# A change to a kernel

A Trainium2 kernel in raw Bass. Each change is traced through the code before it is run; then its result is given, and at the end why.

## The inputs

From the reference program:

~~~python
kernel_name = 'mk_xattn_ffn_d1_seqx_r8_7ddd89'
~~~

The reference program's inputs, by name, type and shape:

~~~text
x: float32 [64, 64, 256]
ctx_1024: float32 [64, 64, 128]
L0_xattn_Wq: float32 [256, 256]
L0_xattn_bq: float32 [256]
L0_xattn_Wk: float32 [128, 256]
L0_xattn_bk: float32 [256]
L0_xattn_Wv: float32 [128, 256]
L0_xattn_bv: float32 [256]
L0_xattn_Wkv_dca: float32 [128, 512]
L0_xattn_bkv_dca: float32 [512]
L0_xattn_qn_w: float32 [16]
L0_xattn_qn_b: float32 [16]
L0_xattn_kn_w: float32 [16]
L0_xattn_kn_b: float32 [16]
L0_xattn_kn_dca_w: float32 [16]
L0_xattn_kn_dca_b: float32 [16]
L0_xattn_Wo: float32 [256, 256]
L0_xattn_bo: float32 [256]
L0_ffn_router_weight: float32 [16, 256]
L0_ffn_e_bias: float32 [16]
L0_ffn_w_up: float32 [16, 256, 128]
L0_ffn_w_down: float32 [16, 128, 256]
L0_ffn_shared_up: float32 [256, 512]
L0_ffn_shared_down: float32 [512, 256]
~~~

## The kernel

This version passes the check below. Parts that the changes do not touch are left out, as marked.

~~~python
import math
from contextlib import ExitStack
import concourse.bass as bass
from concourse import mybir
F32 = mybir.dt.float32
I32 = mybir.dt.int32
ALU = mybir.AluOpType
ACT = mybir.ActivationFunctionType
AX = mybir.AxisListType
P = 128
NB, SQ, D = 64, 64, 256
SK, KD = 64, 128
DCA = 16
SM = SK - DCA
H = 16
HD = D // H
# ... lines 17 to 19 left out
E, MI, SI = 16, 128, 512
# ... lines 21 to 39 left out
DT = PAIRS // 8
# ... lines 41 to 57 left out
class Chain:
    def __init__(self, eng, sem, per_step, step):
        self.eng, self.sem, self.per, self.n = eng, sem, per_step, 0
        self.base = step * per_step
    def done(self, ins):
        self.n += 1
        ins.then_inc(self.sem, 1)
        return self.n
    def need(self, k):
        self.eng.wait_ge(self.sem, self.base + k)
    def link(self, ins):
        self.need(self.done(ins))
    def end(self):
        assert self.n == self.per, (self.n, self.per)
def xattn_moe(nc, x, ctx, Wq, bq, Wk, bk, Wv, bv, Wkvd, bkvd, qn_w, qn_b, kn_w, kn_b, kd_w, kd_b, Wo, bo,
              router, e_bias, w_up, w_down, sh_up, sh_down, out):
    stack = ExitStack()
    with stack:
        def sb(name, shape, dt=F32):
            return stack.enter_context(nc.sbuf_tensor(name, shape, dt))
        def sem(name):
            return stack.enter_context(nc.semaphore(name))
        ps = stack.enter_context(nc.psum_tensor("ps", [P, 8, 512], F32))
        bank = [ps[:, n, :] for n in range(8)]
# ... lines 82 to 89 left out
        ones = sb("ones", [P, P])
# ... lines 91 to 96 left out
        wkv_sb = sb("wkv_sb", [P, 2 * D])
        wkvd_sb = sb("wkvd_sb", [P, 2 * D])
        wo_sb = sb("wo_sb", [P, KC, D])
        bq_sb = sb("bq_sb", [P, D])
# ... lines 101 to 115 left out
        log_seed = sb("log_seed", [P, 1])
        newton = sb("newton", [P, 68])
# ... lines 118 to 180 left out
        rst_d = sbl("rst_d", [P, 4, 2 * DT * H])
# ... lines 182 to 191 left out
        k_d = XN2[:, 0:2 * DT, :]
        sq_d = XN2[:, 2 * DT:4 * DT, :]
        kn_d = XN2[:, 4 * DT:6 * DT, :].rearrange("p (t b) d -> p t b d", b=2)
        wkv_heads = wkv_sb[:, :].rearrange("p (h t d) -> p t h d", t=2, d=HD)
        key_bias = bkv_sb[:, :].rearrange("p (h t d) -> p t h d", t=2, d=HD)[:, 0, :, :]
# ... lines 197 to 201 left out
        er = [wkv_sb[:, :], wkvd_sb[:, :]]
# ... lines 203 to 207 left out
        gath = [kdT[:, 16 * n:16 * n + 16, :, :].rearrange("p (k j t) s d -> p k j (t s d)", k=2, j=GT) for n in range(2)]
        gath += [XN2[:, 4 * UNROLL + 4 * n:4 * UNROLL + 4 * n + 4, :].rearrange("p (k j) d -> p k j d", k=2)
# ... lines 210 to 216 stand in the diff
        s_w1 = sem("shared_weights_loaded")
        s_w2 = sem("ffn_weights_loaded")
        s_zero = sem("slots_zeroed")
        s_const = sem("constants_ready")
# ... lines 221 to 229 left out
        s_ch = sem("setup_chain")
# ... lines 231 to 245 left out
        s_xT = sem("xT_ready")
# ... lines 247 to 252 left out
        s_sqk = sem("k_squares_ready")
        s_sqq = sem("q_squares_ready")
# ... lines 255 to 258 left out
        s_kbd = sem("k_main_blocks_ready")
# ... lines 260 to 288 left out
        d_k = sem("dca_k_ready")
        d_v = sem("dca_v_ready")
        d_sq = sem("dca_squares_ready")
# ... lines 292 to 297 stand in the diff
        s_iota = sem("tile_numbers_ready")
        s_xTc = [sem(f"xT_chunk_loaded{j}") for j in range(2)]
# ... lines 300 to 331 left out
        def heads_of(w):
            return w.rearrange("p (h d) -> p h d", h=H)
        def row1(v):
# ... lines 335 to 346 stand in the diff
        def head_var_count(g):
            return N_HV_SETUP * min(g + 1, 2) + N_HV * max(g - 1, 0)
        def active(g):
            return 0 <= g < GROUPS
        def tile_experts(eng, i):
            experts = eng.value_load(experts_i[0:1, i:i + 1])
# ... lines 353 to 359 stand in the diff
                return bank[0]
# ... lines 361 to 367 left out
        rank_ps = [[b[:, 0:TT * E], b[:, TT * E:2 * TT * E]] for b in (bank[0], ffn_bank[3])]
        block = stack.enter_context(nc.Block())
        @block.sync
        def _(sp):
# ... lines 372 to 376 left out
            def load_y(g):
                if g >= 2:
# ... lines 379 to 388 stand in the diff
                             ctx[8 * u:8 * u + 8, SM:SK, :].rearrange("n k d -> k n d")).then_inc(d_in, 16)
            load_x(1)
            for i, v in enumerate((qn_w, qn_b, kn_w, kn_b, kd_w, kd_b)):
                sp.dma_start(ln_in[i:i + 1, :].rearrange("a (r d) -> a r d", d=HD),
                             row1(v).unsqueeze(1).to_broadcast([1, P // HD, HD])).then_inc(s_wl, 16)
            for c, v in enumerate((bk, bv)):
# ... lines 395 to 403 left out
            def place_dca(g):
                if g == 0:
                    sp.wait_ge(s_vz, N_VZ)
                if g < 2:
                    sp.wait_ge(d_v, 2 * DT)
# ... lines 409 to 419 left out
            def zero_slots(part, g):
                n = SLOT_TILES // GROUPS // 2
                row = P * n * (2 * g + part)
                sp.dma_start(slot_x[row:row + P * n, :].rearrange("(t p) d -> p t d", p=P),
                             zeros[:, :].unsqueeze(1).to_broadcast([P, n, D])).then_inc(s_zero, 16)
# ... lines 425 to 451 left out
            def load_shared(n):
                if n < 2 * KC:
                    k, cols = n // 2, slice(SI // 2 * (n % 2), SI // 2 * (n % 2 + 1))
                    sp.dma_start(su_sb[:, k, cols], sh_up[k * P:(k + 1) * P, cols]).then_inc(s_w1, 16)
# ... lines 456 to 464 left out
            sp.wait_ge(s_const, N_CONST)
            for i in range(GROUPS + 5):
                step(i)
            def tiles(dram, n):
                return dram[UNROLL * P * n:UNROLL * P * (n + 1), :].rearrange("(j p) d -> p j d", p=P)
            def load_tiles(i):
                for h in range(2):
                    if i:
                        sp.wait_ge(s_eT_ps, 2 * i + (h - 1))
                    sp.dma_start(xt[:, h, :, :], tiles(slot_x, 2 * i + h)).then_inc(s_xt[h], 16)
            def store_tiles(i):
                for h in range(2):
                    sp.wait_ge(s_y, 2 * i + (h + 1))
                    sp.dma_start(tiles(slot_y, 2 * i + h), ey[:, h, :, :]).then_inc(s_ys[h], 16)
# ... lines 479 to 519 left out
        def _(pool):
            pool.memset(ones[:, :], 1.0).then_inc(s_const, 1)
            pool.memset(zeros[:, :], 0.0).then_inc(s_const, 1)
            pool.memset(ident[:, :], 0.0).then_inc(s_const, 1)
            pool.wait_ge(s_const, 3)
            pool.affine_select(out=ident[:, :], in_=ident[:, :], compare_op=ALU.not_equal, fill=1.0, base=0,
                               pattern=[[-1, P]], channel_multiplier=1).then_inc(s_const, 1)
            pool.affine_select(out=tri[:, :], in_=zeros[:, 0:P], compare_op=ALU.is_gt, fill=-1.0, base=0,
                               pattern=[[1, P]], channel_multiplier=-1).then_inc(s_const, 1)
            pool.affine_select(out=eighth[:, :], in_=ones[:, 0:8], compare_op=ALU.is_ge, fill=0.0, base=0,
                               pattern=[[-16, 8]], channel_multiplier=1).then_inc(s_const, 1)
            pool.wait_ge(s_const, 6)
            pool.affine_select(out=eighth[:, :], in_=eighth[:, :], compare_op=ALU.is_ge, fill=0.0, base=15,
                               pattern=[[16, 8]], channel_multiplier=-1).then_inc(s_const, 1)
            pool.wait_ge(s_const, 7)
            pool.tensor_tensor(quad[:, :], eighth[:, 0:4], eighth[:, 4:8], ALU.add).then_inc(s_const, 1)
            pool.wait_ge(s_const, 8)
            pool.tensor_tensor(half[:, :], quad[:, 0:2], quad[:, 2:4], ALU.add).then_inc(s_const, 1)
            blocks = ident[:, :].rearrange("p (k u e) -> p k u e", k=KC, e=ER)[:, :, :, 0:E]
            pool.tensor_tensor(pick[:, :, :], blocks[:, 0, :, :], blocks[:, 1, :, :], ALU.add).then_inc(s_const, 1)
            pool.memset(sq[:, :, :, HD], EPS_HEAD).then_inc(s_const, 1)
            pool.memset(ln_eps[:, :, 0], 0.0).then_inc(s_const, 1)
            pool.memset(ln_eps[:, :, 1], EPS_LN).then_inc(s_const, 1)
            pool.memset(minus[:, :], -1.0).then_inc(s_const, 1)
            pool.memset(log_seed[:, :], math.log(SEED)).then_inc(s_const, 1)
            pool.memset(newton[:, :], NEWTON).then_inc(s_const, 1)
            pool.memset(var[:, :], 1.0).then_inc(s_const, 1)
            pool.memset(mv[:, :, :], 1.0).then_inc(s_const, 1)
# ... lines 548 to 566 left out
            def add_bo(g):
                pool.wait_ge(s_x[g % XBUF], 16 * (g // XBUF + 1))
                if g == 0:
                    pool.wait_ge(s_bo, 1)
                    pool.wait_ge(d_kv_ps, 2 * DT)
                pool.tensor_tensor(X2[:, 2 * g:2 * g + 2, :], x_in[:, g % XBUF, :, :],
                                   bo_sb[:, :].unsqueeze(1).to_broadcast([P, 2, D]), ALU.add).then_inc(s_xbo, 1)
            def newton_roots(b):
# ... lines 575 to 577 left out
                pool.tensor_tensor(shift[:, :], var[:, 2:4], minus[:, :], ALU.mult).then_inc(s_nw, 1)
                pool.tensor_tensor(t, r, r, ALU.mult).then_inc(s_nw, 1)
                pool.wait_ge(s_nw, n + 2)
                pool.tensor_tensor(t, t, v, ALU.mult).then_inc(s_nw, 1)
                pool.wait_ge(s_nw, n + 3)
                pool.tensor_tensor(t, newton[:, :], t, ALU.subtract).then_inc(s_nw, 1)
                pool.wait_ge(s_nw, n + 4)
                pool.tensor_tensor(r, r, t, ALU.mult).then_inc(s_nw, 1)
                pool.wait_ge(s_nw, n + 5)
                pool.tensor_tensor(shift[:, :], shift[:, :], root[:, 6:8], ALU.mult).then_inc(s_nw, 1)
# ... lines 588 to 594 left out
            def normalise_q(g):
                if g >= 1:
                    pool.wait_ge(s_qT_ps, g)
                pool.tensor_tensor(qn[:, :, :].rearrange("p u (h d) -> p (u h) d", d=HD),
                                   q_sb[:, :, :].rearrange("p u (h d) -> p (u h) d", d=HD),
                                   root[:, 40:72].unsqueeze(2).to_broadcast([P, 32, HD]), ALU.mult)\
# ... lines 601 to 607 left out
            def dca_blocks(g):
                if g < 2:
                    pool.wait_ge(d_kT, DT // 2 * (g + 1))
                else:
                    pool.wait_ge(s_s_ps, 2 * g - 2)
                for j in range(2):
                    last = pool.tensor_tensor(k_bd[:, g % 2, :, :, j, SM:SK], kdT[:, 2 * g:2 * g + 2, :, :],
# ... lines 615 to 620 stand in the diff
                                   ln_col[:, 6:10].unsqueeze(2).to_broadcast([P, 4, P]), ALU.add).then_inc(s_bcol, 1)
            pool.wait_ge(s_const, N_CONST + 1)
            rp = Chain(pool, s_rp, 2 * N_RP, 0)
            def first_sums(b):
                t = slice(RB * b, RB * b + RB)
                pool.wait_ge(s_sig, RB // 2 * (b + 1))
                rp.link(pool.tensor_tensor(sel[0][:, t, :], sig[:, t, :],
                                           ebias_sb[:, :].unsqueeze(1).to_broadcast([P, RB, E]), ALU.add))
# ... lines 629 to 634 left out
            def head_vars(g):
                n = head_var_count(g - 1)
                pool.wait_ge(s_sqk, g + 1)
                pool.wait_ge(s_sqq, g + 1)
                width = HD
                src = sq
                while width > 1:
                    width //= 2
                    pool.tensor_tensor(sq_sum[:, :, :, 0:width], src[:, :, :, 0:width], src[:, :, :, width:2 * width],
                                       ALU.add).then_inc(s_hv, 1)
                    n += 1
                    pool.wait_ge(s_hv, n)
                    src = sq_sum
                pool.tensor_tensor(var[:, 8:72].rearrange("p (n h) -> p n h", n=2).unsqueeze(3), sq_sum[:, :, :, 0:1],
                                   sq[:, :, :, HD:], ALU.add).then_inc(s_hv, 1)
            def step(i):
                if active(i - 3):
                    for u in range(2):
# ... lines 653 to 662 stand in the diff
                if i >= 2 and active(i):
                    head_vars(i)
                if i < GROUPS + 3:
# ... lines 666 to 673 stand in the diff
                add_ctx(GROUPS - 1, u)
            scatter_pace = {6: (s_u_ps, 8), 9: (s_u_ps, 9), 11: (s_l_ps, 16), 15: (s_u_ps, 11), 19: (s_dr, 5), 21: (s_cnt_ps, 2),
# ... lines 676 to 733 left out
        def _(act):
            def evac(dst, src):
                return act.activation(dst, src, ACT.Copy)
            def copy_yT(g):
# ... lines 738 to 742 left out
                evac(yT[:, :, :, 0:SM],
                     bank[1][:, 0:2 * P].rearrange("p (u b k) -> p u b k", u=2, b=2)[:, :, :, 0:SM]).then_inc(s_yT, 1)
            def copy_xT(g):
# ... lines 746 to 748 left out
                evac(xnT[:, :, :, :], bank[1].rearrange("p (u k n) -> p u k n", u=2, k=KC)).then_inc(s_xT, 1)
            def copy_v(g):
# ... lines 751 to 755 left out
                evac(v_cols[:, HP * 4 * (g % VBUF):HP * 4 * (g % VBUF + 1), 0:HD],
                     bank[0].rearrange("p (m d) -> p m d", d=HD)).then_inc(s_vp, 1)
# ... lines 758 to 769 left out
            def normalise_x2(g):
                act.wait_ge(s_nw, N_RT * (g + 5))
                for u in range(2):
                    row, dst = (x_[:, 2 * g + u:2 * g + u + 1, :].rearrange("p a n -> p (a n)") for x_ in (X2, XN2))
                    last = act.activation(dst, row, ACT.Identity, bias=shift[:, u:u + 1],
                                          scale=root[:, 6 + u:7 + u])
                last.then_inc(s_xn2, 1)
            def square_k(g):
                act.wait_ge(s_k, g + 1)
                act.activation(sq[:, 0, :, 0:HD], k_sb[:, :, :].rearrange("p b (h d) -> p (b h) d", d=HD),
                               ACT.Square, scale=0.25).then_inc(s_sqk, 1)
            def square_q(g):
                act.wait_ge(s_q, g + 1)
                act.activation(sq[:, 1, :, 0:HD], q_sb[:, :, :].rearrange("p u (h d) -> p (u h) d", d=HD),
                               ACT.Square, scale=0.25).then_inc(s_sqq, 1)
            def main_blocks(g):
# ... lines 786 to 792 left out
                last.then_inc(s_kbd, 1)
            def copy_qT(g):
                act.wait_ge(s_qT_ps, g + 1)
                if g >= 1:
                    act.wait_ge(s_s_ps, 2 * g)
                act.activation(qT[:, :, :, :], bank[2].rearrange("p (u c n) -> p u c n", u=2, c=KC), ACT.Identity,
                               bias=ln_col[:, 1:2], scale=ln_col[:, 0:1]).then_inc(s_qT, 1)
            def exponent(g, u):
                act.wait_ge(s_sub, 2 * g + (u + 1))
                act.activation(probs[:, u, :, :], probs[:, u, :, :], ACT.Exp, scale=SCALE).then_inc(s_exp, 1)
# ... lines 803 to 805 left out
            def copy_ctx(g):
                act.wait_ge(s_c_ps, g + 1)
                evac(ctxT[:, :, :, :], bank[1].rearrange("p (u c n) -> p u c n", u=2, c=KC)).then_inc(s_c, 1)
            def copy_xn2T(g):
# ... lines 810 to 812 left out
                evac(xn2T[:, :, :, :].rearrange("p k u n -> p u k n"),
                     bank[6].rearrange("p (u k n) -> p u k n", u=2, k=KC)).then_inc(s_x2T, 1)
            def copy_logitsT(g):
# ... lines 816 to 818 left out
                evac(logT[:, :], bank[0][:, 0:P]).then_inc(s_lT, 1)
            def exp_logits(g):
# ... lines 821 to 828 stand in the diff
                                   bias=ln_col[:, 5:6], scale=ln_col[:, 4:5]).then_inc(d_kT, 1)
            def shared_act(c, blocks=range(NM)):
# ... lines 831 to 838 left out
            def step(i):
# ... lines 840 to 843 left out
                        copy_probsT(i - 3, u)
                if i == GROUPS + 2:
# ... lines 846 to 851 stand in the diff
                    exponent(i - 2, 0)
# ... lines 853 to 872 left out
                if active(i):
# ... lines 874 to 886 stand in the diff
                act.dma_start(wq_sb[:, k, :], Wq[k * P:(k + 1) * P, :]).then_inc(s_wq, 16)
            act.dma_start(bq_sb[:, :], all_rows(bq)).then_inc(s_wb, 16)
            act.dma_start(bkv_sb[:, 0:D], all_rows(bk)).then_inc(s_wb, 16)
            act.dma_start(bkv_sb[:, D:], all_rows(bv)).then_inc(s_wb, 16)
            act.dma_start(wkvd_sb[:, :], Wkvd).then_inc(s_wd, 16)
            act.dma_start(bkvd_sb[:, :], all_rows(bkvd[0:D])).then_inc(s_wd, 16)
            def copy_dca_v(n):
                act.wait_ge(d_k, n + 1)
                evac(v_d[:, n, :], dca_kv_bank[n][:, D:]).then_inc(d_v, 1)
            def square_dca(m):
                act.wait_ge(d_k, DT * (m + 1))
                act.activation(sq_d[:, DT * m:DT * m + DT, :], k_d[:, DT * m:DT * m + DT, :], ACT.Square)\
                    .then_inc(d_sq, 1)
            def copy_dca_yT(n):
                act.wait_ge(d_yT_ps, n + 1)
                evac(yT_d[:, DT * n:DT * n + DT, :], bank[2 + n].rearrange("p (n k) -> p n k", n=DT)).then_inc(d_yT, 1)
            def dca_seeds(n):
                cols = slice(n * DT * H, (n + 1) * DT * H)
# ... lines 905 to 911 stand in the diff
            copy_v(0)
# ... lines 913 to 919 left out
            for n in range(DT):
                copy_dca_v(n)
            square_dca(0)
            act.wait_ge(s_prep_ps, 1)
            act.wait_ge(s_vz, N_VZ)
            evac(ln_col[:, :], bank[6][:, 0:10]).then_inc(s_col, 1)
# ... lines 926 to 943 stand in the diff
            shared_act(1, range(0, 1))
# ... lines 945 to 997 left out
            for c in range(4, 8):
# ... lines 999 to 1005 stand in the diff
                    for m in range(DT):
                        last = pe.transpose(bank[2 + n][:, m * P:(m + 1) * P], y_d[:, n * DT + m, :], ident[:, :])
                    last.then_inc(d_yT_ps, 1)
            def dca_kv(n):
# ... lines 1010 to 1012 left out
                if n >= DT:
                    pe.wait_ge(d_k, n - DT + 1)
                    pe.wait_ge(d_v, n - DT + 1)
                pe.matmul(dca_kv_bank[n], yT_d[:, n, :], wkvd_sb[:, :], start=True, stop=True).then_inc(d_kv_ps, 1)
            def sum_wq():
                pe.wait_ge(s_centred, 1)
                for k in range(KC):
                    last = pe.matmul(bank[5][:, 0:D], ones[:, :], wq_sb[:, k, :], start=(k == 0), stop=(k == KC - 1))
                last.then_inc(s_sum_ps, 1)
            def transpose_vectors():
                pe.wait_ge(s_wl, 16 * 10)
                pe.transpose(bank[6][:, 0:10], ln_in[:, :], ident[0:10, 0:10])
                for k in range(KC):
                    last = pe.transpose(bank[6][:, 16 + k * E:16 + (k + 1) * E], router_in[:, k * P:(k + 1) * P],
                                        ident[0:E, 0:E])
                last.then_inc(s_prep_ps, 1)
            def bias_through_wo():
                pe.wait_ge(s_bcol, 1)
                pe.wait_ge(s_wo, 16 * 4)
                pe.wait_ge(s_k, 2)
                for n in range(4):
# ... lines 1034 to 1045 stand in the diff
                        pe.wait_ge(s_kbd, 2)
                    for b in range(2):
                        for c in range(KC):
                            last = pe.transpose(dca_kT_bank[t][:, (2 * c + b) * P:(2 * c + b + 1) * P],
                                                kn_d[:, t, b, c * P:(c + 1) * P], ident[:, :])
                    last.then_inc(d_kT_ps, 1)
            def transpose_y(g):
                pe.wait_ge(s_y_in[g % 2], 16 * (g // 2 + 1))
                if g >= 3:
# ... lines 1055 to 1060 stand in the diff
            def transpose_x(g):
                pe.wait_ge(s_x[g % XBUF], 16 * (g // XBUF + 1))
                pe.wait_ge(s_yT, g + 1)
                for u in range(2):
                    for k in range(KC):
                        last = pe.transpose(bank[1][:, (u * KC + k) * P:(u * KC + k + 1) * P],
                                            x_in[:, g % XBUF, u, k * P:(k + 1) * P], ident[:, :])
                last.then_inc(s_xT_ps, 1)
            def project_q(g):
                pe.wait_ge(s_xT, g + 1)
# ... lines 1071 to 1073 left out
                elif g == 1:
                    pe.wait_ge(s_q, 1)
                elif g >= 5:
# ... lines 1077 to 1084 left out
            def project_k(g):
# ... lines 1086 to 1091 left out
                if g == 3:
                    pe.wait_ge(d_kT, 3)
                if g >= 3:
                    pe.wait_ge(s_norm, 2 * g - 5)
                elif g >= 1:
                    pe.wait_ge(s_k, g)
                for u in range(2):
                    last = pe.matmul(bank[7][:, u * D:(u + 1) * D], yT[:, u, :, :].rearrange("p b k -> p (b k)"),
                                     wkv_heads[:, 0, :, :], start=True, stop=True)
                last.then_inc(s_k_ps, 1)
            def project_v(g):
                if g >= 2:
                    pe.wait_ge(s_pT, 2 * g - 3)
                elif g == 1:
                    pe.wait_ge(s_q, 2)
# ... lines 1107 to 1113 stand in the diff
                            last = pe.matmul(bank[0][SK * q:SK * q + SK, (2 * u + b) * P:(2 * u + b + 1) * P],
                                             yT[:, u, b, :], wkv_heads[:, 1, q:H:2, :], start=True, stop=True)
                last.then_inc(s_v_ps, 1)
            def transpose_k(g):
                pe.wait_ge(s_kn, g + 1)
                if g == 0:
                    pe.wait_ge(s_col, 2)
                if g >= 2:
# ... lines 1122 to 1134 stand in the diff
                    for c in range(KC):
                        last = pe.transpose(bank[2][:, (u * KC + c) * P:(u * KC + c + 1) * P],
                                            qn[:, u, c * P:(c + 1) * P], ident[:, :])
                last.then_inc(s_qT_ps, 1)
            def scores(g, u):
                if u == 0:
                    if g == 0:
                        pe.wait_ge(d_k, 2 * DT)
                        pe.wait_ge(d_v, 2 * DT)
                    pe.wait_ge(s_kbd, g + 1)
# ... lines 1145 to 1192 left out
            def transpose_ctx(g):
                pe.wait_ge(s_ctx, 2 * g + 2)
                if active(g + 3):
                    pe.wait_ge(s_xT, g + 4)
# ... lines 1197 to 1210 left out
            def transpose_xn2(g):
                pe.wait_ge(s_xn2, g + 1)
                if active(g + 3):
                    pe.wait_ge(s_kbd, g + 4)
# ... lines 1215 to 1219 left out
            def route(g):
# ... lines 1221 to 1223 left out
                elif g == GROUPS - 4:
# ... lines 1225 to 1227 left out
                for k in range(KC):
                    for u in range(2):
                        rows = slice(ER * (2 * k + u), ER * (2 * k + u) + ER)
                        last = pe.matmul(bank[0][rows, 0:P], router_sb[:, k, :], xn2T[:, k, u, :], start=True, stop=True)
                last.then_inc(s_lT_ps, 1)
            def logits_back(g):
                pe.wait_ge(s_lT, g + 1)
                pe.matmul(bank[4][:, 0:2 * E], logT[:, :], pick[:, :, :].rearrange("p u e -> p (u e)"),
                          start=True, stop=True).then_inc(s_l_ps, 1)
# ... lines 1237 to 1243 stand in the diff
                if active(i - 3):
                    transpose_probs(i - 3, 0)
# ... lines 1246 to 1291 left out
            def shared_up(c, blocks=range(NM)):
# ... lines 1293 to 1295 left out
                for m in blocks:
# ... lines 1297 to 1300 left out
                    elif c > 2:
# ... lines 1302 to 1316 left out
            def ranks(f):
                pe.wait_ge(s_oh, f + 1)
                chosen = etmp[f].rearrange("p t e -> p (t e)")
# ... lines 1320 to 1325 stand in the diff
            sum_wq()
            project_k(0)
# ... lines 1328 to 1334 left out
            transpose_vectors()
            project_q(1)
# ... lines 1337 to 1348 stand in the diff
            shared_up(1, range(2, 3))
            route(GROUPS - 2)
# ... lines 1351 to 1440 left out
            shared_down(7, range(0, 2))
            shared_down(7, range(2, 3))
# ... lines 1443 to 1449 stand in the diff
                    k = ch.done(dve.tensor_reduce(means[:, i, :], w, AX.X, ALU.add))
                ch.need(k)
                ch.link(dve.tensor_scalar(means, means, -1.0 / HD, None, ALU.mult))
                for i, w in enumerate(heads):
                    k = ch.done(dve.tensor_tensor(w, w, means[:, i, :].unsqueeze(2).to_broadcast([P, H, HD]), ALU.add))
                return k
            def x_stats(g):
# ... lines 1457 to 1461 left out
                if g == 0:
                    dve.wait_ge(s_const, N_CONST + 1)
# ... lines 1464 to 1475 left out
            def gather_vars(b):
# ... lines 1477 to 1480 left out
                if b >= 0:
# ... lines 1482 to 1490 stand in the diff
                if g >= 1:
                    dve.wait_ge(s_qn, g)
                dve.wait_ge(s_nw, N_RT * (g + 1))
                for u in range(2):
                    last = dve.scalar_tensor_tensor(q_sb[:, u, :], bank[0][:, u * D:(u + 1) * D], root[:, 4 + u:5 + u],
                                                    bq_sb[:, :], ALU.mult, ALU.add)
                last.then_inc(s_q, 1)
            def copy_k(g):
# ... lines 1499 to 1501 left out
                dve.tensor_tensor(k_sb[:, :, :].rearrange("p b (h d) -> p b h d", d=HD),
                                  bank[7].rearrange("p (b h d) -> p b h d", b=2, d=HD),
                                  key_bias[:, :, :].unsqueeze(1).to_broadcast([P, 2, H, HD]), ALU.add)\
# ... lines 1505 to 1521 left out
            def normalise_ctx(g, u):
# ... lines 1523 to 1529 left out
                dve.tensor_tensor(ctx_parts[:, u, :, :, :].rearrange("p (n q) t d -> p q n t d", q=2),
                                  blocks[:, :, :, 0:2 * HD].rearrange("p q n (t d) -> p q n t d", t=2),
                                  inverse.unsqueeze(4).to_broadcast([P, 2, HP, 2, HD]), ALU.mult).then_inc(s_norm, 1)
            def residual(g):
# ... lines 1534 to 1536 left out
                dve.tensor_tensor(rows, bank[7].rearrange("p (u n) -> p u n", u=2), rows, ALU.add).then_inc(s_x2, 1)
            def step(i):
# ... lines 1539 to 1547 left out
                if i == GROUPS + 2:
                    rank_sums(0, ch_first, range(0, 2))
# ... lines 1550 to 1558 stand in the diff
                    best_experts(0, ch_first, BATCH[0])
                if i == 15:
# ... lines 1561 to 1737 left out
            def expert_act(i, h):
# ... lines 1739 to 1741 left out
                dve.scalar_tensor_tensor(ea[:, h, :], ffn_bank[h], 0.0, er[h], ALU.max, ALU.mult).then_inc(s_ea, 1)
# ... lines 1743 to 1755 left out
            def combine(u):
                n = u % GBUF
                dve.wait_ge(s_g[n], 16 * 2 * GT * (u // GBUF + 1))
                for k in range(2):
                    if k:
                        dve.wait_ge(s_gc, u + 1)
                    for j in range(GT):
                        t = GT * u + j
                        row = X2[:, t, :]
                        last = dve.scalar_tensor_tensor(row, gath[n][:, k, j, :], gate[:, k, t:t + 1],
                                                        row, ALU.mult, ALU.add)
                    last.then_inc(s_used if k else s_gc, 1)
            def dca_k(n):
                dve.wait_ge(d_kv_ps, n + 1)
                dve.tensor_tensor(k_d[:, n, :], dca_kv_bank[n][:, 0:D], bkvd_sb[:, 0:D], ALU.add).then_inc(d_k, 1)
            def dca_variances(n):
                dve.wait_ge(d_sq, n + 1)
                cols = slice(n * DT * H, (n + 1) * DT * H)
                ch.link(dve.tensor_reduce(rst_d[:, 3, cols], sq_d[:, n * DT:(n + 1) * DT, :]
# ... lines 1775 to 1805 stand in the diff
            dve.sem_inc(s_centred, 1)
            copy_q(0)
            x_stats(1)
            gather_vars(0)
            head_vars(0)
# ... lines 1811 to 1814 left out
            dve.wait_ge(s_col, 2)
            dve.tensor_scalar(k_w2[:, :], half[:, :], ln_col[:, 2:3], None, ALU.mult)
# ... lines 1817 to 1834 stand in the diff
                step(i)
            sigmoid(GROUPS - 3)
            tile_table(0, ch_first)
            weights(0, ch_first)
            ch_first.end()
            sigmoid(GROUPS - 2)
            sigmoid(GROUPS - 1)
            ch = Chain(dve, s_rt[1], N_RT1, 0)
# ... lines 1843 to 1909 left out
~~~

## The check

Each version is built for the chip and then run in the instruction-level simulator with its race detector on. The run must end, and the outputs must be finite and agree with the reference within bounds. A version can fail by a data race, a semaphore race, a deadlock, NaN or inf, wrong values, a read of memory that it has not written, or a refusal by the build. The simulator fills memory that was never written with NaN and refuses most reads of bytes that still belong to an earlier tile.

## Change 1, to the kernel above

~~~diff
--- before.py
+++ after.py
@@ -210,7 +210,8 @@
                  for n in range(GBUF - 2)]
         s_wd = sem("dca_weights_loaded")
         s_wq = sem("q_weights_loaded")
-        s_wk = sem("kv_weights_loaded")
+        s_wk = sem("k_weights_loaded")
+        s_wv = sem("v_weights_loaded")
         s_wb = sem("biases_loaded")
         s_wl = sem("head_vectors_loaded")
         s_wo = sem("output_weights_loaded")
@@ -292,6 +293,7 @@
         d_var = sem("dca_variances_ready")
         d_ln = sem("dca_log_variances")
         d_seed = sem("dca_root_seeds")
+        d_nw = sem("dca_newton_chain")
         d_kn = sem("dca_kn_ready")
         d_kT_ps = sem("dca_kT_in_psum")
         d_kT = sem("dca_kT_stored")
@@ -335,12 +337,6 @@
             return v.rearrange("(a n) -> a n", a=1)
         def all_rows(v, n=P):
             return v.partition_broadcast(n)
-        def root_square(dve, r, t):
-            return dve.tensor_tensor(t, r, r, ALU.mult)
-        def root_error(dve, v, t):
-            return dve.scalar_tensor_tensor(t, t, -0.5, v, ALU.mult, ALU.mult)
-        def root_better(dve, r, t):
-            return dve.scalar_tensor_tensor(r, t, 1.5, r, ALU.add, ALU.mult)
         def pair_at(n):
             r, c = n // 2, n % 2
             return 4 * c + r
@@ -353,7 +349,7 @@
             return [[eng.snap(((experts >> (4 * (UNROLL * h + j))) & (E - 1)) * D) for j in range(UNROLL)]
                     for h in range(2)]
         dca_kv_bank = [bank[2 + n % 4] for n in range(2 * DT)]
-        dca_kT_bank = [bank[n] for n in (2, 3, 7, 6)]
+        dca_kT_bank = [bank[n] for n in (1, 6, 7, 6)]
         ffn_bank = [bank[n] for n in (1, 2, 3, 5, 0, 4, 6, 7)]
         def up_bank(c, m):
             if c == 0 and m < NM - 1:
@@ -379,10 +375,10 @@
                     sp.wait_ge(s_yT_ps, g - 1)
                 sp.dma_start(y_in[:, g % 2, :, :], ctx[4 * g:4 * g + 4, :, :].rearrange("(u b) k d -> (b k) u d", b=2))\
                     .then_inc(s_y_in[g % 2], 16)
+            load_y(0)
             load_x(0)
-            load_y(0)
+            sp.dma_start(wkv_sb[:, D:], Wv).then_inc(s_wv, 16)
             sp.dma_start(wkv_sb[:, 0:D], Wk).then_inc(s_wk, 16)
-            sp.dma_start(wkv_sb[:, D:], Wv).then_inc(s_wk, 16)
             load_y(1)
             for u in range(8):
                 sp.dma_start(y_d[u * DCA:(u + 1) * DCA, :, :],
@@ -615,6 +611,23 @@
                                               half[:, j:j + 1].unsqueeze(1).unsqueeze(1)
                                               .to_broadcast([P, 2, SETS, DCA]), ALU.mult)
                 last.then_inc(s_kbdd, 1)
+            def dca_normalise(n):
+                cols = slice(n * DT * H, (n + 1) * DT * H)
+                v, r, t = (rst_d[:, m, cols] for m in (0, 1, 3))
+                pool.wait_ge(d_seed, n + 1)
+                pool.tensor_tensor(t, r, r, ALU.mult).then_inc(d_nw, 1)
+                pool.wait_ge(d_nw, 4 * n + 1)
+                pool.tensor_tensor(t, t, v, ALU.mult).then_inc(d_nw, 1)
+                pool.wait_ge(d_nw, 4 * n + 2)
+                pool.tensor_tensor(t, newton[:, 0:DT * H], t, ALU.subtract).then_inc(d_nw, 1)
+                pool.wait_ge(d_nw, 4 * n + 3)
+                pool.tensor_tensor(r, r, t, ALU.mult).then_inc(d_nw, 1)
+                pool.wait_ge(d_nw, 4 * n + 4)
+                for t in range(DT // 2 * n, DT // 2 * (n + 1)):
+                    pool.tensor_tensor(kn_d[:, t, :, :].rearrange("p b (h d) -> p (b h) d", d=HD),
+                                       k_d[:, 2 * t:2 * t + 2, :].rearrange("p b (h d) -> p (b h) d", d=HD),
+                                       rst_d[:, 1, 2 * t * H:2 * (t + 1) * H].unsqueeze(2)
+                                       .to_broadcast([P, 2 * H, HD]), ALU.mult).then_inc(d_kn, 1)
             def bias_columns():
                 pool.wait_ge(s_col, 1)
                 pool.tensor_tensor(bias_cols[:, :, :], zeros[:, 0:P].unsqueeze(1).to_broadcast([P, 4, P]),
@@ -653,10 +666,14 @@
                         add_ctx(i - 3, u)
                 if active(i - 1):
                     normalise_q(i - 1)
+                    if i == 1:
+                        bias_columns()
+                    if i < 3:
+                        dca_normalise(i - 1)
+                    if i == 2:
+                        add_bo(0)
                     if i > 1:
                         add_bo(i - 1)
-                    else:
-                        bias_columns()
                     dca_blocks(i - 1)
                 if i in (9, 13):
                     first_sums((i - 9) // 4)
@@ -666,8 +683,6 @@
                     newton_roots(i)
                 if active(i):
                     normalise_k(i)
-                if i == 1:
-                    add_bo(0)
             for i in range(-1, GROUPS + 2):
                 step(i)
             for u in range(2):
@@ -821,8 +836,8 @@
                 act.wait_ge(s_l_ps, g + 1)
                 act.activation(sig[:, 2 * g:2 * g + 2, :], bank[4][:, 0:2 * E].rearrange("p (u e) -> p u e", u=2),
                                ACT.Exp, scale=-1.0).then_inc(s_l, 1)
-            def copy_dca_kT(half_no):
-                for t in range(DT // 2 * half_no, DT // 2 * (half_no + 1)):
+            def copy_dca_kT(tiles):
+                for t in tiles:
                     act.wait_ge(d_kT_ps, t + 1)
                     act.activation(kdT[:, :, :, :].rearrange("p (u t) s k -> p t u s k", t=DT)[:, t, :, :, :],
                                    dca_kT_bank[t].rearrange("p (s u k) -> p u s k", s=SETS, u=8), ACT.Identity,
@@ -846,6 +861,8 @@
                     shared_act(0, range(2, 3))
                 if 1 <= i < GROUPS + 4:
                     root_seeds(i - 1)
+                if i == 2:
+                    square_dca(1)
                 if active(i):
                     copy_yT(i)
                 if active(i - 2):
@@ -874,13 +891,14 @@
                     square_k(i)
                 if active(i - 1):
                     main_blocks(i - 1)
+                if i == 2:
+                    copy_dca_kT(range(2, 4))
+                    copy_qT(1)
                 if active(i - 2):
                     exponent(i - 2, 1)
                 if active(i):
                     square_q(i)
-                if i == 2:
-                    copy_dca_kT(1)
-                if active(i - 1):
+                if i > 2 and active(i - 1):
                     copy_qT(i - 1)
             act.preload_act_table_set("natural_log_exp_and_others")
             for k in range(KC):
@@ -905,7 +923,8 @@
                 act.wait_ge(d_var, n + 1)
                 act.activation(rst_d[:, 2, cols], rst_d[:, 0, cols], ACT.Ln).then_inc(d_ln, 1)
                 act.wait_ge(d_ln, n + 1)
-                act.activation(rst_d[:, 1, cols], rst_d[:, 2, cols], ACT.Exp, scale=-0.5).then_inc(d_seed, 1)
+                act.activation(rst_d[:, 1, cols], rst_d[:, 2, cols], ACT.Exp, bias=log_seed[:, 0:1], scale=-0.5)\
+                    .then_inc(d_seed, 1)
             copy_yT(0)
             copy_xT(0)
             root_seeds(-1)
@@ -926,18 +945,16 @@
             evac(router_sb[:, :, 0:E], bank[6][:, 16:16 + KC * E].rearrange("p (k e) -> p k e", k=KC))\
                 .then_inc(s_col, 1)
             square_k(1)
-            for n in range(DT, DT + 2):
-                copy_dca_v(n)
             dca_seeds(0)
             act.wait_ge(s_prep, 1)
             main_blocks(0)
-            for n in range(DT + 2, 2 * DT):
+            for n in range(DT, 2 * DT):
                 copy_dca_v(n)
             act.wait_ge(s_col, 1)
-            copy_dca_kT(0)
+            copy_dca_kT(range(0, 1))
+            copy_qT(0)
+            copy_dca_kT(range(1, 2))
             square_q(1)
-            copy_qT(0)
-            square_dca(1)
             for i in range(2, GROUPS + 3):
                 step(i)
             act.wait_ge(s_pv_ps, 2 * GROUPS)
@@ -999,7 +1016,11 @@
                 shared_act(c)
         @block.tensor
         def _(pe):
-            pe.wait_ge(s_const, 4)
+            def warm():
+                pe.wait_ge(s_const, 1)
+                for n in range(14):
+                    pe.matmul(bank[4][:, 0:P], ones[:, :], ones[:, :], start=True, stop=True)
+                pe.wait_ge(s_const, 4)
             def transpose_dca_y():
                 pe.wait_ge(d_in, 16 * 8)
                 for n in range(2):
@@ -1034,12 +1055,13 @@
                     last = pe.matmul(bank[7][:, 0:D], bias_cols[:, n, :], wo_sb[:, n % KC, :],
                                      start=(n == 0), stop=(n == 3))
                 last.then_inc(s_bo_ps, 1)
-            def transpose_dca_k(half_no):
-                for t in range(DT // 2 * half_no, DT // 2 * (half_no + 1)):
+            def transpose_dca_k(tiles):
+                for t in tiles:
                     pe.wait_ge(d_kn, t + 1)
-                    if t < 2:
-                        pe.wait_ge(d_k, DT + t + 1)
-                        pe.wait_ge(d_v, DT + t + 1)
+                    if t == 0:
+                        pe.wait_ge(s_xT, 2)
+                    elif t == 1:
+                        pe.wait_ge(s_kbd, 1)
                     elif t == 2:
                         pe.wait_ge(s_k, 3)
                     else:
@@ -1055,6 +1077,8 @@
                     pe.wait_ge(s_pT, 2 * g - 5)
                 elif g >= 1:
                     pe.wait_ge(s_xT, g)
+                if g == 2:
+                    pe.wait_ge(d_kT, 1)
                 for u in range(2):
                     last = pe.transpose(bank[1][:, u * P:(u + 1) * P], y_in[:, g % 2, u, :], ident[:, :])
                 last.then_inc(s_yT_ps, 1)
@@ -1107,7 +1131,7 @@
                 else:
                     pe.wait_ge(s_yT, 1)
                     pe.wait_ge(s_vz, 1)
-                    pe.wait_ge(s_wk, 16 * 2)
+                    pe.wait_ge(s_wv, 16)
                 for u in range(2):
                     for b in range(2):
                         for q in range(2):
@@ -1122,13 +1146,15 @@
                     pe.wait_ge(s_norm, 2 * g - 3)
                 elif g >= 1:
                     pe.wait_ge(s_kbd, g)
+                    pe.wait_ge(d_kT, 2)
                 for s in range(SETS):
                     last = pe.transpose(bank[6][:, s * P:(s + 1) * P], kn[:, s * P:(s + 1) * P], ident[:, :])
                 last.then_inc(s_kT_ps, 1)
             def transpose_q(g):
                 pe.wait_ge(s_qn, g + 1)
                 if g == 0:
-                    pe.wait_ge(d_kT, 1)
+                    pe.wait_ge(d_k, DT + 1)
+                    pe.wait_ge(d_v, DT + 1)
                 if g >= 1:
                     pe.wait_ge(s_sub, 2 * g)
                 for u in range(2):
@@ -1237,7 +1263,7 @@
             def step(i):
                 if active(i - 4):
                     attn_out(i - 4)
-                if active(i - 2):
+                if i > 2 and active(i - 2):
                     transpose_q(i - 2)
                 if active(i - 5):
                     transpose_xn2(i - 5)
@@ -1320,6 +1346,7 @@
                 for n, counts in enumerate((tri, ones)):
                     last = pe.matmul(rank_ps[f][n], counts[:, :], chosen, start=True, stop=True)
                 last.then_inc(s_cnt_ps, 1)
+            warm()
             transpose_y(0)
             transpose_x(0)
             project_v(0)
@@ -1337,12 +1364,14 @@
             transpose_k(0)
             for n in range(DT, 2 * DT):
                 dca_kv(n)
+            transpose_dca_k(range(0, 1))
+            transpose_q(0)
+            transpose_dca_k(range(1, 2))
             bias_through_wo()
-            transpose_dca_k(0)
             for i in range(2, GROUPS + 3):
                 step(i)
                 if i == 2:
-                    transpose_dca_k(1)
+                    transpose_dca_k(range(2, 4))
             attn_out(GROUPS - 1)
             transpose_xn2(GROUPS - 2)
             logits_back(GROUPS - 3)
@@ -1443,7 +1472,7 @@
             shared_down(7, range(3, 4))
         @block.vector
         def _(dve):
-            ch = Chain(dve, s_ch, 26, 0)
+            ch = Chain(dve, s_ch, 20, 0)
             def centre(first, heads):
                 means = wmean[:, first:first + len(heads), :]
                 for i, w in enumerate(heads):
@@ -1482,9 +1511,9 @@
                     dve.wait_ge(s_nw, N_RT * (b + 1))
                 dve.tensor_tensor(var[:, 0:8].rearrange("p (s t) -> p t s", s=2), mv[:, :, :], ln_eps[:, :, :],
                                   ALU.add).then_inc(s_var, 1)
-            def head_vars(g):
-                for n, squared in enumerate((s_sqk, s_sqq)):
-                    dve.wait_ge(squared, g + 1)
+            def head_vars(g, kinds=(0, 1)):
+                for n in kinds:
+                    dve.wait_ge((s_sqk, s_sqq)[n], g + 1)
                     dve.tensor_reduce(var[:, 8 + 32 * n:40 + 32 * n], sq[:, n, :, :], AX.X, ALU.add).then_inc(s_hv, 1)
             def copy_q(g):
                 dve.wait_ge(s_q_ps, g + 1)
@@ -1550,9 +1579,6 @@
                 if active(i - 3):
                     score_max(i - 3, 1)
                     subtract_max(i - 3, 1)
-                if i == 3:
-                    dca_normalise(1)
-                    ch.end()
                 if i == 11:
                     second_group(0, ch_first, BATCH[0])
                 if i in (12, 13):
@@ -1775,31 +1801,20 @@
                                           .rearrange("p n (h d) -> p (n h) d", d=HD), AX.X, ALU.add))
                 dve.tensor_scalar(rst_d[:, 0, cols], rst_d[:, 3, cols], 1.0 / HD, EPS_HEAD, ALU.mult, ALU.add)\
                     .then_inc(d_var, 1)
-            def dca_normalise(n):
-                dve.wait_ge(d_seed, n + 1)
-                v, r, t = (rst_d[:, m, n * DT * H:(n + 1) * DT * H] for m in (0, 1, 3))
-                ch.link(root_square(dve, r, t))
-                ch.link(root_error(dve, v, t))
-                ch.link(root_better(dve, r, t))
-                for t in range(DT // 2 * n, DT // 2 * (n + 1)):
-                    dve.tensor_tensor(kn_d[:, t, :, :].rearrange("p b (h d) -> p (b h) d", d=HD),
-                                      k_d[:, 2 * t:2 * t + 2, :].rearrange("p b (h d) -> p (b h) d", d=HD),
-                                      rst_d[:, 1, 2 * t * H:2 * (t + 1) * H].unsqueeze(2)
-                                      .to_broadcast([P, 2 * H, HD]), ALU.mult).then_inc(d_kn, 1)
             x_stats(0)
             gather_vars(-1)
             dve.wait_ge(s_wq, 16 * 2)
             ch.need(centre(0, [heads_of(wq_sb[:, 0, :]), heads_of(wq_sb[:, 1, :])]))
             dve.sem_inc(s_centred, 1)
-            dve.wait_ge(s_wk, 16 * 2)
+            dve.wait_ge(s_wk, 16)
             ch.need(centre(2, [wkv_heads[:, 0, :, :]]))
             dve.sem_inc(s_centred, 1)
-            dve.wait_ge(s_wb, 16 * 3)
-            ch.need(centre(3, [heads_of(bq_sb[:, :]), key_bias]))
             dve.wait_ge(s_sum_ps, 1)
             for c in range(KC):
                 last = dve.scalar_tensor_tensor(wq_sb[:, c, :], bank[5][:, 0:D], -1.0 / D, wq_sb[:, c, :], ALU.mult, ALU.add)
             last.then_inc(s_centred, 1)
+            dve.wait_ge(s_wb, 16 * 3)
+            ch.need(centre(3, [heads_of(bq_sb[:, :]), key_bias]))
             copy_k(0)
             dve.wait_ge(s_wd, 16 * 2)
             ch.need(centre(5, [heads_of(wkvd_sb[:, 0:D]), heads_of(bkvd_sb[:, :])]))
@@ -1817,18 +1832,19 @@
             dve.tensor_scalar(k_b2[:, :], half[:, :], ln_col[:, 3:4], None, ALU.mult).then_inc(s_prep, 1)
             for n in range(DT, DT + 2):
                 dca_k(n)
-            dca_normalise(0)
+            head_vars(1, (0,))
             for n in range(DT + 2, 2 * DT):
                 dca_k(n)
             copy_q(1)
             x_stats(2)
             gather_vars(1)
-            head_vars(1)
+            head_vars(1, (1,))
             dve.wait_ge(s_bo_ps, 1)
             dve.tensor_tensor(bo_sb[:, :], bank[7][:, 0:D], bo_sb[:, :], ALU.add).then_inc(s_bo, 1)
             score_max(0, 0)
             subtract_max(0, 0)
             dca_variances(1)
+            ch.end()
             dve.wait_ge(s_wo, 16 * 4)
             dve.wait_ge(s_iota, 2 + UNROLL)
             for i in range(3, GROUPS + 4):
~~~

### Trace

1. The diff, hunk by hunk.
 - Semaphores: `s_wk` is split into `s_wk` and `s_wv`; `d_nw` is new.
 - The three DVE root helpers are removed.
 - `dca_kT_bank` goes from banks (2,3,7,6) to (1,6,7,6).
 - SP: `load_y(0)` moves before `load_x(0)`; Wv is loaded before Wk, each with its own semaphore.
 - Pool: `dca_normalise` arrives, with `d_nw` and `d_kn`; `add_bo(0)` and `bias_columns` move.
 - ACT: `copy_dca_kT` takes tiles; the seed gets a `log_seed` bias; `copy_qT` and `square_dca(1)` move.
 - PE: `warm()` on bank 4; new waits in `transpose_dca_k`, `transpose_y`, `transpose_k`, `transpose_q`; `project_v` waits on `s_wv`.
 - DVE: chain 26 to 20; `head_vars` is split; `s_wk` wait is 16; the wq correction moves before `centre(3)`; `dca_normalise` leaves.

2. Chain count. `centre(0)` with two views makes 2+1+2 = 5, `centre(2)` 3, `centre(3)` 5, `centre(5)` 5: total 18. Two `dca_variances` links give 20. The removed function had 3 links twice, so 26-6 = 20, and `ch.end()` after `dca_variances(1)` is satisfied.

3. Pool `dca_normalise`. `d_nw` rises by 4 per call; the waits 4n+1 to 4n+4 follow each increment, from one engine only, so no other increment meets them. `newton[:, 0:DT * H]` is 64 columns (DT = 32/8 = 4, H = 16) of 68. The formula r(N - r²v) is that of `newton_roots`, and the seed now carries `log_seed`, as the new formula needs. All operands are SBUF, legal for GpSimd. `t` is rebound to an integer only after its last use as a tensor. v comes from DVE through `d_var`, then Ln, `d_ln`, Exp and `d_seed`. Closed.

4. Bank reuse. t=0 takes bank 1 after `s_xT` 2, when the evacuation of group 1 has read it; `transpose_y(2)` adds a wait for `d_kT` 1. t=1 takes bank 6 after `s_kbd` 1, and `transpose_k(1)` waits for `d_kT` 2. t=2 keeps bank 7 and t=3 keeps bank 6 with their old conditions. `transpose_q(0)` on bank 2 now waits for `d_k` 5 and `d_v` 5, which are the readers of `dca_kv_bank[4]` = bank 2. dca_kv(0) on the same bank was read earlier by the same engines. `warm()` writes bank 4 before `dca_kv(2)` does, both on PE, and needs only `ones`, whose memset is among those before `s_const`. Is `s_const >= 1` certainly met by the `ones` memset? It is the first Pool increment and the Pool queue is in order. Closes on the printed lines.

5. Deadlock around the new order. Pool step 1: `dca_normalise(0)` needs `d_seed` 1, from ACT `dca_seeds(0)`, placed before `main_blocks(0)`. Then PE transposes t=0, q(0), t=1; ACT copies t=0, qT(0), t=1 in the same order. Pool `dca_blocks(0)` then meets `d_kT` 2. `copy_dca_v` up to 7 needs `d_k` 8; DVE reaches it after `head_vars(1, (0,))`, which needs `s_sqk` 2 from `square_k(1)`, already earlier on ACT. `head_vars(1, (1,))` needs `square_q(1)`, after the t=1 copy; nothing in that path waits on it. No cycle in the printed lines.

6. Does `head_vars(1, (0,))` overwrite `var[:, 8:40]` while `newton_roots(0)` reads it? It now precedes the `s_nw` waits of `copy_q(1)` and `gather_vars(1)`. Before it, DVE did `dca_k(4)`, waiting for `d_kv_ps` 5; PE ran `transpose_k(0)` (`s_kn` 1) before `dca_kv(4)`; `normalise_k(0)` follows `newton_roots(0)`, whose reads of `var` are each waited out. Ordered.

7. The weight split. Loads: `wkv_sb[:, D:]` from Wv with `s_wv`, `wkv_sb[:, 0:D]` from Wk with `s_wk`. Readers use `wkv_heads = wkv_sb[:, :].rearrange("p (h t d) -> p t h d", t=2, d=HD)`. The 512 columns split as h=16, t=2, d=16, so `wkv_heads[:, 0, h]` is columns 32h to 32h+15. Heads 0–7 lie in columns 0–255 (the Wk load), heads 8–15 in 256–495 (the Wv load). The keys are therefore not the first half.

8. DVE: `dve.wait_ge(s_wk, 16)` then `centre(2, [wkv_heads[:, 0, :, :]])`, which reduces and rewrites all 16 heads. Head 8 reads columns 256–271, written by the Wv DMA under `s_wv`. Does another wait cover it? The other DVE waits before it are those of `x_stats(0)`, `gather_vars(-1)`, `s_wq` and the chain's own around `centre(0, ...)`; none printed names `s_wv`, and the DVE does not wait on `project_v` there. Issue order on SP puts Wv first, but the Trainium skill's page on DMA says completion is not FIFO per issuing engine and that only the completion semaphore orders data. So this access has no wait on the Wv load's own semaphore.

9. PE: `project_v(0)` waits `s_yT` 1, `s_vz` 1, `s_wv` 16, then reads `wkv_heads[:, 1, q:H:2, :]`. For q=0 and h=0 that is columns 16–31, written by the Wk DMA, which SP issues after Wv. `s_yT` follows the ctx load; neither it nor `s_vz` carries Wk. The old wait of 32 on `s_wk` covered both halves; the new one leaves half the operand unordered.

10. Remaining: moving `centre(3)` after the wq correction touches `bq_sb` and `key_bias`, used by `copy_q` and `copy_k` on DVE after `ch.need`. `s_centred` still counts in the same order. Closed.

11. Weighing: step 9 is a missing ordering on every schedule, between a DMA write and an engine access of `wkv_sb`. If timing were unlucky, unwritten bytes could also be read, but the race holds regardless of timing and the detector is on. The forecast is a data race on `wkv_sb`, in the setup phase.

Verdict before the run: it fails with a data race (chance of passing: 5 in 100).

### Result

The version failed with a data race.

~~~text
RaceCondition: Single-core race (core 0)
READ(wkv_sb) without proper synchronization with prior op WRITE(wkv_sb) that updates k_weights_loaded to 16, but this READ only waited on k_weights_loaded >= 0. The prior op is SDMA packets on HWDGE queue of SP (qSPDynamicHW) engines 0,1,2,3,4,5,6,7,8,9,10,11,12,13,14,15 (#3 on engine 0).
Prior Instruction I-55 :  SP DMACopy out=[dt.float32@wkv_sb_set:[[512, 128], [1, 256]]] in=[dt.float32@in_L0_xattn_Wk_set:[[256, 128], [1, 256]]] queue=qSPDynamicHW mode=Copy oob_is_err=True cce_op=AluOpType.bypass single_packet=False ant_dge_precooked=True  update:S[k_weights_loaded]+=16
Current Instruction I-3875 :  PE Matmult wait:S[v_weights_loaded]>=16 out=[dt.float32@ps_set:[[4096, 64], [1, 128]]] in=[dt.float32@wkv_sb_set+16:[[512, 128], [64, 8], [1, 16]], dt.float32@yT_set:[[256, 128], [1, 64]]] start_tensor_calc=True stop_tensor_calc=True tile_size=(128, 64) tile_position=(0, 0) 
~~~

## Trying a fix

Step 9 found it: the message's READ is the PE matmul of `project_v(0)`, offset 16, stride 64, waiting only on `v_weights_loaded` >= 16, against the SP copy into columns 0–255 that updates `k_weights_loaded`. Step 8's access by `centre(2, ...)` gets a wait on `s_wv` too.

~~~diff
--- before.py
+++ after.py
@@ -1133,4 +1133,5 @@
                     pe.wait_ge(s_vz, 1)
                     pe.wait_ge(s_wv, 16)
+                    pe.wait_ge(s_wk, 16)
                 for u in range(2):
                     for b in range(2):
@@ -1808,4 +1809,5 @@
             dve.sem_inc(s_centred, 1)
             dve.wait_ge(s_wk, 16)
+            dve.wait_ge(s_wv, 16)
             ch.need(centre(2, [wkv_heads[:, 0, :, :]]))
             dve.sem_inc(s_centred, 1)
~~~

Each semaphore is raised by one DMA to 16, so the two waits cover all 512 columns for `project_v(0)` and `centre(2, ...)`. Neither load waits on PE or DVE in the printed lines, so no cycle arises, and no count changes. The split semaphores and the load order stay. The remaining risk is a second fault that this early race hid, most likely in the moved Pool work or the order around step 2, where many lines are left out. Chance of passing: 82 in 100.

The patched version passed the check.

The pass confirms that with the added `pe.wait_ge(s_wk, 16)` and `dve.wait_ge(s_wv, 16)` the order for `wkv_sb` is complete; no run tested either line alone, and the patched version was not run on a chip. This cures the fault. It gives up no overlap that these two readers could safely have had, since each touches columns of both loads: `project_v(0)` and `centre(2, ...)` each wait for both loads again, though the two semaphores and Wv's earlier issue stay.

## Why change 1 failed

The columns a reader touches decide which DMAs must have landed before it reads. The view `wkv_heads` interleaves key and value head by head, so a key view or a value view over all heads spans both loads, whichever weight's name the semaphore bears. Before the change, both loads raised `s_wk`, and the waits for `16 * 2` on PE and DVE were met only when both had fully landed.

A chip could be harmed too: the Trainium skill's DMA page says completion is not FIFO per issuing engine and that only the full semaphore count shows the data has landed. PE could multiply stale weights; not run.

The trace in hindsight. Steps 7 and 9 decided it: the column arithmetic, then the one-sided wait. Step 9 named the very pair that the run reported. Step 8 named a second access, which the message does not report; the patched version adds a wait on `s_wv` for it.

Step 9's remark on `s_vz` rests on left-out lines. The patched version keeps the bank reuse, the `d_nw` chain, the chain of 20, the load order and the new order of the engines' work, so its pass bears out the conclusions of steps 2 to 6 and 10 for the simulator.

To carry over. When one load semaphore is split by weight name, work out from the view's rearrange which columns each reader touches and which DMA fills them; an interleaved head layout can make a "key" or "value" view span both DMAs.
